# A change to a kernel

A Trainium2 kernel in raw Bass. Each change is traced through the code before it is run; then its result is given, and at the end why.

## The inputs

The reference program's inputs, by name, type and shape:

~~~text
r_dense_features: float32 [2048, 128]
ids: int32 [2048, 26]
tbl_0: float32 [1000, 128]
tbl_1: float32 [12500, 128]
tbl_2: float32 [12500, 128]
tbl_3: float32 [125000, 128]
tbl_4: float32 [1000, 128]
tbl_5: float32 [1250, 128]
tbl_6: float32 [1000, 128]
tbl_7: float32 [1000, 128]
tbl_8: float32 [1250, 128]
tbl_9: float32 [1000, 128]
tbl_10: float32 [1000, 128]
tbl_11: float32 [1250, 128]
tbl_12: float32 [12500, 128]
tbl_13: float32 [1250, 128]
tbl_14: float32 [1250, 128]
tbl_15: float32 [1000, 128]
tbl_16: float32 [1250, 128]
tbl_17: float32 [1000, 128]
tbl_18: float32 [12500, 128]
tbl_19: float32 [1000, 128]
tbl_20: float32 [12500, 128]
tbl_21: float32 [1250, 128]
tbl_22: float32 [1000, 128]
tbl_23: float32 [1250, 128]
tbl_24: float32 [12500, 128]
tbl_25: float32 [12500, 128]
W_top1: float32 [607, 512]
b_top1: float32 [512]
W_top2: float32 [512, 256]
b_top2: float32 [256]
W_top3: float32 [256, 1]
~~~

## The kernel

This version passes the check below. Parts that the changes do not touch are left out, as marked.

~~~python
from contextlib import ExitStack
import numpy as np
import concourse.bass as bass
from concourse import mybir
BATCH, FEATS, DIM = 2048, 26, 128
HID1, HID2 = 512, 256
ONEHOT = [4, 6, 7, 9, 10, 15, 17, 19, 22]
VECS = FEATS + 1
PAIRS = VECS * (VECS - 1) // 2
KT, KP = 3, 126
GATHERED = [f for f in range(FEATS) if f not in ONEHOT]
TILES = 16
P = 128
LATE_SPLIT = 3
FIRST_ORDER = list(range(len(ONEHOT) - LATE_SPLIT, len(ONEHOT))) + list(range(len(ONEHOT) - LATE_SPLIT))
def pair_blocks():
    blocks, at = [], 0
    for c0, n in [(0, 2)] + [(c, 3) for c in range(2, VECS - 1, 3)]:
        width = max(c0 + n, 3)
        blocks.append((c0, n, width, at))
        at += n * width
    assert at == KT * KP
    return blocks
def order():
    return [f + 1 for f in GATHERED] + [f + 1 for f in ONEHOT] + [0]
def place(v):
    return order().index(v)
def pair_row(u, v):
    u, v = min(u, v), max(u, v)
    if u == 0:
        return P + v - 1
    return P + FEATS + (u - 1) * FEATS - u * (u - 1) // 2 + v - u - 1
def build(nc, dense_t, ids, ids_t, tables, weights, y):
    fp32, fp32r, i32 = mybir.dt.float32, mybir.dt.float32r, mybir.dt.int32
    ALU, ACT = mybir.AluOpType, mybir.ActivationFunctionType
    TD = 2
    STEPS = TILES // TD
    DS = TD * P
    RP = 125
    NH, NG = len(ONEHOT), len(GATHERED)
    CH = [tables[f].shape[0] // RP for f in ONEHOT]
    CH_AT = [sum(CH[:n]) for n in range(NH)]
    CH_MAX = max(CH)
    assert all(tables[f].shape[0] == RP * c and c % 2 == 0 for f, c in zip(ONEHOT, CH))
    PER = 2
    PACKS = PER * NH
    HP = PACKS // TD
    PW = CH_MAX // PER
    TWO = 2
    PAIRED = PER * TWO
    SPREADS = STEPS * NH // TWO
    RING = 6
    RAWS = 5
    SPLIT_AT_FIRST = NH - LATE_SPLIT
    PARTS = 2
    FG = 4
    GROUPS = (NG + FG - 1) // FG
    M1, M2 = HID1 // P, HID2 // P
    GC = VECS - 1
    HALF = 16
    BL = 32
    ROWS_AT_FIRST = {3: 0, 6: 1, 9: 2, 12: 3, 13: 4}
    ROWS_AFTER = {2: 0, 4: 1, 5: 2, 7: 3, 8: 4}
    TURN_AFTER = RING + 1
    LATE_LAYER1_AFTER = 3
    PAIRS_AFTER = 6
    X_AFTER = 7
    LATE_LOW_AT = {2 * n: SPLIT_AT_FIRST + n for n in range(LATE_SPLIT)}
    SUM_AFTER = 5
    VEC_USES = GROUPS + 2
    STEP_USES = TD + M1 + M2 + 1
    def table_at(d, q):
        return q if d else FIRST_ORDER[q]
    def rows_at(tile, j):
        return VEC_USES * tile + j
    def gram_at(tile, h):
        return VEC_USES * tile + GROUPS + h
    def turn_at(tile):
        d = tile // TD
        if d == STEPS - 1:
            return last_layer1_at(M1) + 1 if tile % TD else STEP_USES * d
        return STEP_USES * d + 1 if tile % TD else max(STEP_USES * d - M2 - 1, 0)
    def layer1_at(d, m):
        return STEP_USES * d + TD + m
    def layer2_at(d, m):
        return STEP_USES * (d + 1) - M2 + m - (d == STEPS - 2)
    def layer3_at(d):
        return STEP_USES * (d + 1) - (d == STEPS - 2)
    def last_layer1_at(m):
        return STEP_USES * (STEPS - 1) + 1 + m
    def last_layer2_at(t, m):
        return last_layer1_at(M1) + (t * (M2 + 2) + m if t else 2 * m)
    def last_layer3_at(t):
        return last_layer2_at(1, M2) if t else last_layer2_at(1, 0) - 1
    def group(j):
        return GATHERED[FG * j:FG * (j + 1)]
    ids_v = ids.rearrange("(p t) f -> p t f", t=TILES)
    ctx = ExitStack()
    with ctx:
        def sb(name, shape, dt=fp32):
            return ctx.enter_context(nc.sbuf_tensor(name, shape, dt))
        def bank(name):
            return ctx.enter_context(nc.psum_tensor(name, [P, 512], fp32))
        def sem(name):
            return ctx.enter_context(nc.semaphore(name))
        ids_all = sb("ids_all", [P, TILES, FEATS], i32)
        rows = sb("rows", [P, TD, NG, DIM])
        xT = sb("xT", [P, 2, DS])
        vecT = sb("vecT", [P, 2, DS, VECS])
        parts = sb("parts", [RP, PARTS, sum(CH), DIM], fp32r)
        onehot = sb("onehot", [RP, RING, PW, DS], fp32r)
        idsT = sb("idsT", [P, TWO * DS], fp32r)
        ids_i = vecT[:, 0, 0:(TWO * DS + VECS - 1) // VECS, :].rearrange("k s v -> k (s v)")[:, 0:TWO * DS].bitcast(i32)
        lines = sb("lines", [97, 2 * DS])
        y_quad = [lines[32 * q:32 * q + 1, :] for q in range(STEPS // 2)]
        pick = sb("pick", [P, SPREADS], fp32r)
        ident = sb("ident", [P, P])
        heights = sorted(set(CH))
        row_i = {c: sb(f"row_i{c}", [RP, c], i32) for c in heights}
        row_f = {c: sb(f"row_f{c}", [RP, c]) for c in heights}
        late_len = max(TD * KT * KP + KT * DS + 2 * BL * GC + (M1 + M2) * DS, RAWS * CH_MAX * DIM)
        late = sb("late", [P, late_len])
        raw = [late[0:RP, n * CH_MAX * DIM:(n + 1) * CH_MAX * DIM] for n in range(RAWS)]
        at = 0
        def late_view(n):
            nonlocal at
            at += n
            return late[:, at - n:at]
# ... lines 129 to 134 left out
        w_all = sb("w_all", [P, weights.shape[1] - HID1])
# ... lines 136 to 138 left out
        w2_at = (1 + KT) * HID1
        w2_sb = w_all[:, w2_at:w2_at + M1 * HID2].rearrange("p (k n) -> p k n", k=M1)
        small = w2_at + M1 * HID2
        w3_sb = w_all[:, small:small + M2]
        b1_sb = w_all[:, small + M2:small + M2 + M1]
        b2_sb = w_all[:, small + M2 + M1:small + 2 * M2 + M1]
        uncut = [w_all[0:RP, n * CH_MAX * DIM:(n + 1) * CH_MAX * DIM] for n in range(LATE_SPLIT)]
        def part(k, n):
            return parts[:, k, CH_AT[n]:CH_AT[n] + CH[n], :].rearrange("p c d -> p (c d)")
        vec_bank = [bank(f"vec_bank{n}") for n in range(2)]
        work = ctx.enter_context(nc.psum_tensor("work", [P, 2, 512], fp32))
        work_bank = [work[:, n, :] for n in range(2)]
        whole = work[0:RP, :, :].rearrange("p n m -> p (n m)")
        sum_bank = [bank(f"sum_bank{n}") for n in range(2)]
# ... lines 153 to 156 left out
        whole_loaded = [sem(f"whole_loaded{n}") for n in range(LATE_SPLIT)]
        whole_copied = sem("whole_copied")
# ... lines 159 to 161 left out
        gathered = [[sem(f"gathered{t}_{n}") for n in range(GROUPS)] for t in range(TD)]
# ... lines 163 to 165 left out
        high_set, low_set = sem("high_set"), sem("low_set")
        w1x_summed = sem("w1x_summed")
        vec_filled, vec_drained = sem("vec_filled"), sem("vec_drained")
        work_filled, work_drained = sem("work_filled"), sem("work_drained")
        last_filled, last_drained = sem("last_filled"), sem("last_drained")
        sum_drained = sem("sum_drained")
        id_filled = sem("id_filled")
        x_copied = sem("x_copied")
# ... lines 174 to 178 left out
        def _(sp):
            sp.dma_start(ids_all[:], ids_v).then_inc(ids_loaded, 16)
            sp.dma_start(ids_i, ids_t).then_inc(ids_t_loaded, 16)
            def load_table(n, dst, loaded):
                src = tables[ONEHOT[n]].rearrange("(p c) d -> p (c d)", c=CH[n])
                sp.dma_start(dst[0:120, :], src[0:120, :]).then_inc(loaded, 16)
                sp.dma_start(dst[120:RP, :], src[120:RP, :]).then_inc(loaded, 16)
            def load_x(d):
                if d >= 2:
                    sp.wait_ge(work_filled, layer1_at(d - 2, M1 - 1) + 1)
                sp.dma_start(xT[:, d % 2, :], dense_t[:, d * DS:(d + 1) * DS]).then_inc(x_loaded[d % 2], 16)
            for n in range(LATE_SPLIT):
                load_table(SPLIT_AT_FIRST + n, uncut[n], whole_loaded[n])
            for n in range(SPLIT_AT_FIRST):
                if n >= RAWS:
                    sp.wait_ge(low_set, n - RAWS + 1)
                load_table(n, raw[n % RAWS][:, 0:CH[n] * DIM], raw_loaded[n])
            load_x(0)
            load_x(1)
            sp.wait_ge(low_set, NH)
            sp.dma_start(w_all[:], weights[:, HID1:]).then_inc(weights_loaded, 16)
            sp.dma_start(w1x2, weights[:, 0:HID1]).then_inc(w1x2_loaded, 16)
            for d in range(2, STEPS):
                load_x(d)
            for q in range(STEPS // 2):
                d = 2 * q + 1
                sp.wait_ge(work_drained, (layer3_at(d) if d < STEPS - 1 else last_layer3_at(TD - 1)) + 1)
                sp.dma_start(y.rearrange("(p q t) o -> q p (t o)", p=P, q=STEPS // 2)[q:q + 1],
                             y_quad[q].rearrange("o (p t) -> o p t", p=P)).then_inc(y_stored, 16)
            sp.wait_ge(y_stored, 16 * (STEPS // 2))
        @block.gpsimd
        def _(pool):
            nc.gpsimd.memset(ident[:], 0.0).then_inc(ident_zero, 1)
            for c in heights:
                nc.gpsimd.iota(row_i[c][:], pattern=[[1, c]], base=0, channel_multiplier=c
                               ).then_inc(rows_numbered, 1)
            pool.wait_ge(ident_zero, 1)
            nc.gpsimd.affine_select(out=ident[:], in_=ident[:], compare_op=ALU.not_equal, fill=1.0, base=0,
                                    pattern=[[-1, P]], channel_multiplier=1).then_inc(ident_set, 1)
            pool.wait_ge(ids_loaded, 16)
            for tile in range(TILES):
                for j in range(GROUPS):
                    if tile >= TD:
                        pool.wait_ge(vec_filled, rows_at(tile - TD, j) + 1)
                    for n, f in enumerate(group(j)):
                        nc.gpsimd.indirect_dma_start(
                            rows[:, tile % TD, FG * j + n, :], None, tables[f],
                            bass.IndirectOffsetOnAxis(ids_all[:, tile, f:f + 1], 0)
                        ).then_inc(gathered[tile % TD][j], 16)
        @block.vector
        def _(dve):
            dve.wait_ge(rows_numbered, len(heights))
            for c in heights:
                nc.vector.tensor_copy(row_f[c][:], row_i[c][:]).then_inc(row_f_set, 1)
            def set_low(n):
                dve.wait_ge(raw_loaded[n], 32)
                dve.wait_ge(high_set, n + 1)
                nc.vector.tensor_tensor(part(1, n), raw[n % RAWS][:, 0:CH[n] * DIM], part(0, n).bitcast(fp32),
                                        ALU.subtract).then_inc(low_set, 1)
            def set_late_low(n):
                dve.wait_ge(high_set, n + 1)
                dve.wait_ge(whole_copied, n - SPLIT_AT_FIRST + 1)
                nc.vector.tensor_tensor(part(1, n), whole[:, 0:CH[n] * DIM], part(0, n).bitcast(fp32),
                                        ALU.subtract).then_inc(low_set, 1)
            def set_pack(d, p):
                n = table_at(d, p // PER)
                width = CH[n] // PER
                c0 = (p % PER) * width
                use = PACKS * d + p
                pair, half = (NH * d + p // PER) // TWO, (NH * d + p // PER) % TWO
                if use % PAIRED == 0:
                    dve.wait_ge(id_filled, pair + 1)
                if use >= RING:
                    dve.wait_ge(pack_done, use - RING + 1)
                numbers = row_f[CH[n]][:, c0:c0 + width]
                got = id_bank[pair % 2][0:RP, half * DS:(half + 1) * DS]
                nc.vector.tensor_tensor(
                    onehot[:, use % RING, 0:width, :],
                    bass.AP(got.tensor, got.offset, [got.ap[0], [0, width], [1, DS]]),
                    bass.AP(numbers.tensor, numbers.offset, [numbers.ap[0], [1, width], [0, DS]]),
                    ALU.is_equal).then_inc(pack_set, 1)
            def turn(tile):
                dve.wait_ge(vec_drained, gram_at(tile, 1) + 1)
                if tile:
                    dve.wait_ge(pairs_set, tile)
                nc.vector.transpose(turned.rearrange("p c i -> p (c i)"),
                                    dots.rearrange("p i c -> p c i")).then_inc(tile_turned, 1)
                if tile >= TD:
                    dve.wait_ge(work_filled, turn_at(tile - TD) + 1)
                dve.wait_ge(tile_turned, tile + 1)
                for c0, n, width, m0 in pair_blocks():
                    last = nc.vector.tensor_copy(
                        pairs[:, tile % TD, m0:m0 + n * width].rearrange("p (c i) -> p c i", i=width),
                        turned[:, c0:c0 + n, 0:width])
                last.then_inc(pairs_set, 1)
            dve.wait_ge(ident_set, 1)
            nc.vector.tensor_copy(pick[:], ident[:, 0:SPREADS]).then_inc(pick_set, 1)
            dve.wait_ge(ids_t_loaded, 16)
            nc.vector.tensor_copy(idsT[:], ids_i).then_inc(ids_cast, 1)
            dve.wait_ge(row_f_set, len(heights))
            for q in range(NH):
                for p in range(PER * q, PER * (q + 1)):
                    set_pack(0, p)
                if table_at(0, q) < SPLIT_AT_FIRST:
                    set_low(table_at(0, q))
            for tile in range(TILES):
                d, t = tile // TD, tile % TD
                for k in range(HP):
                    if tile == 0 and k in LATE_LOW_AT:
                        set_late_low(LATE_LOW_AT[k])
                    if d + 1 < STEPS:
                        set_pack(d + 1, HP * t + k)
                    if k == TURN_AFTER:
                        turn(tile)
                    if tile == 1 and k == SUM_AFTER:
                        dve.wait_ge(weights_loaded, 16)
                        dve.wait_ge(w1x2_loaded, 16)
                        nc.vector.tensor_tensor(w1x, w1x, w1x2, ALU.add).then_inc(w1x_summed, 1)
        @block.scalar
        def _(act):
            def set_high(n):
                act.wait_ge(raw_loaded[n], 32)
                nc.scalar.copy(part(0, n), raw[n % RAWS][:, 0:CH[n] * DIM]).then_inc(high_set, 1)
            def set_late_high(n):
                act.wait_ge(whole_loaded[n - SPLIT_AT_FIRST], 32)
                nc.scalar.copy(part(0, n), uncut[n - SPLIT_AT_FIRST]).then_inc(high_set, 1)
            def copy_whole(n):
                if n > SPLIT_AT_FIRST:
                    act.wait_ge(low_set, n)
                nc.scalar.copy(whole[:, 0:CH[n] * DIM], uncut[n - SPLIT_AT_FIRST]).then_inc(whole_copied, 1)
            def copy_x(d):
                act.wait_ge(x_loaded[d % 2], 16 * (d // 2 + 1))
                if d >= 2:
                    act.wait_ge(vec_filled, gram_at(TD * (d - 2) + TD - 1, 1) + 1)
                nc.scalar.copy(vecT[:, d % 2, :, place(0)], xT[:, d % 2, :]).then_inc(x_copied, 1)
            def drain_sum(d, q):
                use, n = NH * d + q, table_at(d, q)
                if q == 0 and d >= 2:
                    act.wait_ge(vec_filled, gram_at(TD * (d - 2) + TD - 1, 1) + 1)
                act.wait_ge(pack_done, PER * use + PER)
                nc.scalar.copy(vecT[:, d % 2, :, place(ONEHOT[n] + 1)], sum_bank[use % 2][:, 0:DS]
                               ).then_inc(sum_drained, 1)
            def drain_rows(tile, j):
                use = rows_at(tile, j)
                d, t = tile // TD, tile % TD
                n = len(group(j))
                spot = place(group(j)[0] + 1)
                act.wait_ge(vec_filled, use + 1)
                nc.scalar.copy(vecT[:, d % 2, t * P:(t + 1) * P, spot:spot + n].rearrange("d s v -> d v s"),
                               vec_bank[use % 2][:, 0:n * P].rearrange("d (v s) -> d v s", s=P)
                               ).then_inc(vec_drained, 1)
            def drain_gram(tile, h):
                use = gram_at(tile, h)
                if h == 0 and tile:
                    act.wait_ge(tile_turned, tile)
                act.wait_ge(vec_filled, use + 1)
                nc.scalar.copy(dots[:, h * HALF:(h + 1) * HALF, :],
                               vec_bank[use % 2][:, 0:HALF * GC].rearrange("p (i f) -> p i f", f=GC)
                               ).then_inc(vec_drained, 1)
            def drain_pairs(tile):
                use = turn_at(tile)
                act.wait_ge(work_filled, use + 1)
                nc.scalar.copy(pairsT[0:KP, :, tile % TD * P:(tile % TD + 1) * P],
                               work_bank[use % 2][0:KP, 0:KT * P].rearrange("m (b s) -> m b s", b=KT)
                               ).then_inc(work_drained, 1)
            def drain_unit(use, h, m, b, s0, ns):
                if use == layer1_at(0, 0):
                    act.wait_ge(weights_loaded, 16)
                act.wait_ge(work_filled, use + 1)
                nc.scalar.activation(h[:, m, s0:s0 + ns], work_bank[use % 2][:, 0:ns], ACT.Relu,
                                     bias=b[:, m:m + 1]).then_inc(work_drained, 1)
            def drain_layer1(d, m):
                drain_unit(layer1_at(d, m), h1, m, b1_sb, 0, DS)
            def drain_layer2(d, m):
                drain_unit(layer2_at(d, m), h2, m, b2_sb, 0, DS)
            def drain_y(use, d, t0, nt):
                act.wait_ge(work_filled, use + 1)
                at_t = d % 2 * TD + t0
                nc.scalar.copy(y_quad[d // 2].rearrange("o (p t) -> o t p", p=P)[:, at_t:at_t + nt, :],
                               work_bank[use % 2][0:1, 0:nt * P].rearrange("o (t p) -> o t p", t=nt)
                               ).then_inc(work_drained, 1)
            for p in range(PACKS):
                if p % PER == 0 and 1 <= p // PER <= SPLIT_AT_FIRST:
                    set_high(p // PER - 1)
                if p == PER * (NH - 2):
                    set_late_high(SPLIT_AT_FIRST)
                    copy_whole(SPLIT_AT_FIRST)
                if p == PER * (NH - 1):
                    set_late_high(SPLIT_AT_FIRST + 1)
                if p % PER == PER - 1:
                    drain_sum(0, p // PER)
                if p == PACKS // 2:
                    copy_x(0)
                if p in ROWS_AT_FIRST:
                    drain_rows(0, ROWS_AT_FIRST[p])
            copy_whole(SPLIT_AT_FIRST + 1)
            def drain_table(d, p):
                if d < STEPS and p % PER == PER - 1:
                    drain_sum(d, p // PER)
            for tile in range(TILES - 2):
                d, t = tile // TD, tile % TD
                for h in range(2):
                    drain_gram(tile, h)
                    if t == 0 and d:
                        drain_layer1(d - 1, 1 + h)
                    if t == 1 and d and h == 0:
                        drain_layer2(d - 1, 1)
                    if t == 1 and d and h == 1:
                        drain_y(layer3_at(d - 1), d - 1, 0, TD)
                    drain_table(d + 1, HP * t + h)
                    if tile == 0 and h + 2 < LATE_SPLIT:
                        copy_whole(SPLIT_AT_FIRST + h + 2)
                        set_late_high(SPLIT_AT_FIRST + h + 2)
                for k in range(2, HP):
                    drain_table(d + 1, HP * t + k)
                    if k in ROWS_AFTER:
                        drain_rows(tile + 1, ROWS_AFTER[k])
                    if t == 0 and d and k == LATE_LAYER1_AFTER:
                        drain_layer1(d - 1, M1 - 1)
                    if k == PAIRS_AFTER:
                        drain_pairs(tile)
# ... lines 400 to 405 left out
            def drain_last1(m):
                drain_unit(last_layer1_at(m), h1, m, b1_sb, 0, P)
            def drain_last2(t, m):
                drain_unit(last_layer2_at(t, m), h2, m, b2_sb, t * P, P)
            def drain_last_y(t):
                drain_y(last_layer3_at(t), STEPS - 1, t, 1)
# ... lines 412 to 422 left out
            drain_pairs(TILES - 2)
            drain_rows(TILES - 1, 2)
            drain_rows(TILES - 1, 3)
            drain_last1(0)
            drain_rows(TILES - 1, 4)
            drain_last1(1)
            drain_gram(TILES - 1, 0)
            drain_last1(2)
# ... lines 431 to 435 left out
            for m in range(M1):
                act.wait_ge(last_filled, m + 1)
                nc.scalar.activation(h1[:, m, P:DS], last_bank[m][:, 0:P], ACT.Relu, bias=b1_sb[:, m:m + 1]
                                     ).then_inc(last_drained, 1)
# ... lines 440 to 444 left out
        def _(pe):
            def spread_ids(pair):
                if pair >= SPREADS:
                    return
                if pair >= 2:
                    pe.wait_ge(pack_set, PAIRED * (pair - 1))
                row = pick[:, pair:pair + 1]
                nc.tensor.matmul(id_bank[pair % 2][:], bass.AP(row.tensor, row.offset, [row.ap[0], [0, P]]),
                                 idsT[:], start=True, stop=True).then_inc(id_filled, 1)
            def lookup(d, p):
                q = p // PER
                n = table_at(d, q)
                width = CH[n] // PER
                c0 = (p % PER) * width
                use, into = PACKS * d + p, NH * d + q
                at_once = d == 0 and n >= SPLIT_AT_FIRST
                if p % PER == 0 and at_once:
                    pe.wait_ge(whole_loaded[n - SPLIT_AT_FIRST], 32)
                elif p % PER == 0 and (d == 0 or d == 1 and n >= SPLIT_AT_FIRST):
                    pe.wait_ge(high_set, n + 1)
                    pe.wait_ge(low_set, n + 1)
                if p % PER == 0 and into >= 2:
                    pe.wait_ge(sum_drained, into - 1)
                pe.wait_ge(pack_set, use + 1)
                for c in range(width):
                    first, final = p % PER == 0 and c == 0, p % PER == PER - 1 and c == width - 1
                    into_sum, hot = sum_bank[into % 2][:, 0:DS], onehot[:, use % RING, c, :]
                    if at_once:
                        last = nc.tensor.matmul(into_sum, uncut[n - SPLIT_AT_FIRST][:, (c0 + c) * DIM:(c0 + c + 1) * DIM],
                                                hot.bitcast(fp32), start=first, stop=final)
                        continue
                    for k in range(PARTS):
                        last = nc.tensor.matmul(into_sum, parts[:, k, CH_AT[n] + c0 + c, :], hot,
                                                start=first and k == 0, stop=final and k == PARTS - 1)
                last.then_inc(pack_done, 1)
            def free_vec(use):
                if use >= 2:
                    pe.wait_ge(vec_drained, use - 1)
            def transpose_rows(tile, j):
                into = rows_at(tile, j)
                pe.wait_ge(gathered[tile % TD][j], 16 * len(group(j)) * (tile // TD + 1))
                free_vec(into)
                for n in range(len(group(j))):
                    last = nc.tensor.transpose(vec_bank[into % 2][:, n * P:(n + 1) * P],
                                               rows[:, tile % TD, FG * j + n, :], ident[:])
                last.then_inc(vec_filled, 1)
            def gram(tile, h):
                into = gram_at(tile, h)
                d, t = tile // TD, tile % TD
                if h == 0:
                    pe.wait_ge(sum_drained, NH * (d + 1))
                    pe.wait_ge(x_copied, d + 1)
                    pe.wait_ge(vec_drained, rows_at(tile, GROUPS - 1) + 1)
                free_vec(into)
                for i in range(HALF):
                    for j in range(4):
                        s = t * P + BL * j + h * HALF + i
                        last = nc.tensor.matmul(vec_bank[into % 2][BL * j:BL * j + GC, i * GC:(i + 1) * GC],
                                                vecT[:, d % 2, s, 0:GC], vecT[:, d % 2, s, 1:VECS],
                                                start=True, stop=True)
                last.then_inc(vec_filled, 1)
            def free_work(use):
                if use >= 2:
                    pe.wait_ge(work_drained, use - 1)
            def transpose_pairs(tile):
                use = turn_at(tile)
                pe.wait_ge(pairs_set, tile + 1)
                free_work(use)
                for b in range(KT):
                    last = nc.tensor.transpose(work_bank[use % 2][0:KP, b * P:(b + 1) * P],
                                               pairs[:, tile % TD, b * KP:(b + 1) * KP], ident[:])
                last.then_inc(work_filled, 1)
            def unit1(use, d, m, s0, ns):
                free_work(use)
                cols, out = slice(m * P, (m + 1) * P), work_bank[use % 2][:, 0:ns]
                nc.tensor.matmul(out, w1x[:, cols], xT[:, d % 2, s0:s0 + ns], start=True, stop=False)
                if m == 0:
                    pe.wait_ge(work_drained, use)
                for b in range(KT):
                    last = nc.tensor.matmul(out, w1p[:, b, cols], pairsT[0:KP, b, s0:s0 + ns],
                                            start=False, stop=(b == KT - 1))
                last.then_inc(work_filled, 1)
            def unit2(use, m, s0, ns):
                free_work(use)
                if m == 0:
                    pe.wait_ge(work_drained, use)
                for b in range(M1):
                    last = nc.tensor.matmul(work_bank[use % 2][:, 0:ns], w2_sb[:, b, m * P:(m + 1) * P],
                                            h1[:, b, s0:s0 + ns], start=(b == 0), stop=(b == M1 - 1))
                last.then_inc(work_filled, 1)
            def unit3(use, s0, ns):
                pe.wait_ge(work_drained, use)
                for b in range(M2):
                    last = nc.tensor.matmul(work_bank[use % 2][0:1, 0:ns], w3_sb[:, b:b + 1], h2[:, b, s0:s0 + ns],
                                            start=(b == 0), stop=(b == M2 - 1))
                last.then_inc(work_filled, 1)
            def layer1(d, m):
                unit1(layer1_at(d, m), d, m, 0, DS)
            def layer2(d, m):
                unit2(layer2_at(d, m), m, 0, DS)
            def layer3(d):
                unit3(layer3_at(d), 0, DS)
            def table_step(d, p):
                if d == STEPS:
                    return
                if (PACKS * d + p) % PAIRED == PAIRED - 1:
                    spread_ids((NH * d + p // PER) // TWO + 2)
                lookup(d, p)
            pe.wait_ge(pick_set, 1)
            pe.wait_ge(ids_cast, 1)
            spread_ids(0)
            spread_ids(1)
            pe.wait_ge(ident_set, 1)
            for p in range(PACKS):
                table_step(0, p)
                if p in ROWS_AT_FIRST:
                    transpose_rows(0, ROWS_AT_FIRST[p])
            for tile in range(TILES - 2):
                d, t = tile // TD, tile % TD
                for h in range(2):
                    gram(tile, h)
                    if t == 0 and d:
                        layer1(d - 1, 1 + h)
                    if t == 1 and d and h == 0:
                        layer2(d - 1, 1)
                    if t == 1 and d and h == 1:
                        layer3(d - 1)
                    table_step(d + 1, HP * t + h)
                for k in range(2, HP):
                    table_step(d + 1, HP * t + k)
                    if k in ROWS_AFTER:
                        transpose_rows(tile + 1, ROWS_AFTER[k])
                    if t == 0 and d and k == LATE_LAYER1_AFTER:
                        layer1(d - 1, M1 - 1)
                    if k == PAIRS_AFTER:
                        transpose_pairs(tile)
                if t == 0 and d:
                    layer2(d - 1, 0)
                if t == 1:
                    if d == 0:
                        pe.wait_ge(w1x_summed, 1)
                    layer1(d, 0)
            def last1(m):
                unit1(last_layer1_at(m), STEPS - 1, m, 0, P)
            def last2(t, m, drained, first):
                use = last_layer2_at(t, m)
                free_work(use)
                for b in range(M1):
                    if m == 0:
                        pe.wait_ge(drained, first + b + 1)
                    last = nc.tensor.matmul(work_bank[use % 2][:, 0:P], w2_sb[:, b, m * P:(m + 1) * P],
                                            h1[:, b, t * P:(t + 1) * P], start=(b == 0), stop=(b == M1 - 1))
                last.then_inc(work_filled, 1)
            def last3(t):
                use = last_layer3_at(t)
                free_work(use)
                for b in range(M2):
                    pe.wait_ge(work_drained, last_layer2_at(t, b) + 1)
                    last = nc.tensor.matmul(work_bank[use % 2][0:1, 0:P], w3_sb[:, b:b + 1],
                                            h2[:, b, t * P:(t + 1) * P], start=(b == 0), stop=(b == M2 - 1))
                last.then_inc(work_filled, 1)
# ... lines 606 to 617 left out
            transpose_rows(TILES - 1, 2)
            transpose_rows(TILES - 1, 3)
            last1(0)
            transpose_rows(TILES - 1, 4)
            last1(1)
            gram(TILES - 1, 0)
            last1(2)
# ... lines 625 to 631 left out
            last2(0, 1, work_drained, last_layer1_at(0))
            pe.wait_ge(work_drained, turn_at(TILES - 1) + 1)
            for m in range(M1):
                for b in range(KT):
# ... lines 636 to 642 left out
def kernel(**inputs):
# ... lines 644 to 647 left out
    def add(name, a):
        a = np.ascontiguousarray(a)
        arrays[f"in_{name}"] = a
        aps[name] = nc.dram_tensor(f"in_{name}", a.shape, mybir.dt.from_np(a.dtype), kind="ExternalInput").ap()
    dense, ids = np.asarray(inputs["r_dense_features"]), np.asarray(inputs["ids"])
    add("dense_t", dense.reshape(P, TILES, DIM).transpose(2, 1, 0).reshape(DIM, BATCH))
    add("ids", ids)
    ids_t = ids.reshape(P, TILES // 2, 2, FEATS)[..., ONEHOT].transpose(1, 3, 2, 0)
    ids_t = np.concatenate([ids_t[0:1][:, FIRST_ORDER], ids_t[1:]])
    ids_t = ids_t.reshape(TILES // 2 * len(ONEHOT) // 2, 4 * P)
    add("ids_t", np.concatenate([ids_t, np.zeros((P - ids_t.shape[0], 4 * P), ids_t.dtype)]))
    for f in range(FEATS):
        add(f"tbl_{f}", inputs[f"tbl_{f}"])
    w1, w2, w3 = (np.asarray(inputs[f"W_top{n}"]) for n in (1, 2, 3))
    by_pair = np.zeros((KT * KP, HID1), w1.dtype)
    for c0, n, width, m0 in pair_blocks():
# ... lines 664 to 673 left out
    y = nc.dram_tensor("out_y", (BATCH, 1), mybir.dt.float32, kind="ExternalOutput").ap()
# ... lines 675 to 677 left out
~~~

## The check

Each version is built for the chip and then run in the instruction-level simulator with its race detector on. The run must end, and the outputs must be finite and agree with the reference within bounds. A version can fail by a data race, a semaphore race, a deadlock, NaN or inf, wrong values, a read of memory that it has not written, or a refusal by the build. The simulator fills memory that was never written with NaN and refuses most reads of bytes that still belong to an earlier tile.

## Change 1, to the kernel above

~~~diff
--- before.py
+++ after.py
@@ -8,11 +8,20 @@
 VECS = FEATS + 1
 PAIRS = VECS * (VECS - 1) // 2
 KT, KP = 3, 126
-GATHERED = [f for f in range(FEATS) if f not in ONEHOT]
+SOMETIMES = 0
+GATHERED = [f for f in range(FEATS) if f not in ONEHOT and f != SOMETIMES] + [SOMETIMES]
 TILES = 16
 P = 128
-LATE_SPLIT = 3
-FIRST_ORDER = list(range(len(ONEHOT) - LATE_SPLIT, len(ONEHOT))) + list(range(len(ONEHOT) - LATE_SPLIT))
+STEPS = TILES // 2
+LOOKED_UP = ONEHOT + [SOMETIMES]
+TEN_STEPS = [3, 5, 7]
+LATE_SPLIT = 4
+SPLIT_AT_FIRST = len(LOOKED_UP) - LATE_SPLIT
+def step_tables(d):
+    always = list(range(len(ONEHOT)))
+    if d == 0:
+        return always[SPLIT_AT_FIRST:] + always[:SPLIT_AT_FIRST]
+    return always + ([len(ONEHOT)] if d in TEN_STEPS else [])
 def pair_blocks():
     blocks, at = [], 0
     for c0, n in [(0, 2)] + [(c, 3) for c in range(2, VECS - 1, 3)]:
@@ -34,27 +43,26 @@
     fp32, fp32r, i32 = mybir.dt.float32, mybir.dt.float32r, mybir.dt.int32
     ALU, ACT = mybir.AluOpType, mybir.ActivationFunctionType
     TD = 2
-    STEPS = TILES // TD
+    SLOTS = 3
     DS = TD * P
     RP = 125
-    NH, NG = len(ONEHOT), len(GATHERED)
-    CH = [tables[f].shape[0] // RP for f in ONEHOT]
-    CH_AT = [sum(CH[:n]) for n in range(NH)]
+    NT, NG = len(LOOKED_UP), len(GATHERED)
+    CH = [tables[f].shape[0] // RP for f in LOOKED_UP]
+    CH_AT = [sum(CH[:n]) for n in range(NT)]
     CH_MAX = max(CH)
-    assert all(tables[f].shape[0] == RP * c and c % 2 == 0 for f, c in zip(ONEHOT, CH))
+    assert all(tables[f].shape[0] == RP * c and c % 2 == 0 for f, c in zip(LOOKED_UP, CH))
     PER = 2
-    PACKS = PER * NH
-    HP = PACKS // TD
+    NH = [len(step_tables(d)) for d in range(STEPS)]
     PW = CH_MAX // PER
     TWO = 2
     PAIRED = PER * TWO
-    SPREADS = STEPS * NH // TWO
+    SPREADS = -(-sum(NH) // TWO)
     RING = 6
-    RAWS = 5
-    SPLIT_AT_FIRST = NH - LATE_SPLIT
+    RAWS = 4
     PARTS = 2
     FG = 4
     GROUPS = (NG + FG - 1) // FG
+    assert FG * (GROUPS - 1) == NG - 1
     M1, M2 = HID1 // P, HID2 // P
     GC = VECS - 1
     HALF = 16
@@ -67,14 +75,25 @@
     X_AFTER = 7
     LATE_LOW_AT = {2 * n: SPLIT_AT_FIRST + n for n in range(LATE_SPLIT)}
     SUM_AFTER = 5
-    VEC_USES = GROUPS + 2
     STEP_USES = TD + M1 + M2 + 1
     def table_at(d, q):
-        return q if d else FIRST_ORDER[q]
+        return step_tables(d)[q]
+    def sum_at(d, q):
+        return sum(NH[:d]) + q
+    def pack_at(d, p):
+        return PER * sum_at(d, 0) + p
+    def half_packs(d):
+        return PER * NH[d] // TD if d < STEPS else PER * NH[0] // TD
+    def groups(tile):
+        return GROUPS - (tile // TD in TEN_STEPS)
     def rows_at(tile, j):
-        return VEC_USES * tile + j
+        return sum(groups(n) + 2 for n in range(tile)) + j
     def gram_at(tile, h):
-        return VEC_USES * tile + GROUPS + h
+        return rows_at(tile, groups(tile)) + h
+    def same_rows(tile, j):
+        return [n for n in range(tile % TD, tile, TD) if j < groups(n)]
+    def slot(tile):
+        return tile % SLOTS
     def turn_at(tile):
         d = tile // TD
         if d == STEPS - 1:
@@ -103,10 +122,13 @@
             return ctx.enter_context(nc.psum_tensor(name, [P, 512], fp32))
         def sem(name):
             return ctx.enter_context(nc.semaphore(name))
+        def step_vec(d, v):
+            first, second = (vecT[:, slot(TD * d + t), :, v:v + 1] for t in range(TD))
+            return bass.AP(first.tensor, first.offset, [first.ap[0], [second.offset - first.offset, TD], [VECS, P]])
         ids_all = sb("ids_all", [P, TILES, FEATS], i32)
         rows = sb("rows", [P, TD, NG, DIM])
         xT = sb("xT", [P, 2, DS])
-        vecT = sb("vecT", [P, 2, DS, VECS])
+        vecT = sb("vecT", [P, SLOTS, P, VECS])
         parts = sb("parts", [RP, PARTS, sum(CH), DIM], fp32r)
         onehot = sb("onehot", [RP, RING, PW, DS], fp32r)
         idsT = sb("idsT", [P, TWO * DS], fp32r)
@@ -118,7 +140,7 @@
         heights = sorted(set(CH))
         row_i = {c: sb(f"row_i{c}", [RP, c], i32) for c in heights}
         row_f = {c: sb(f"row_f{c}", [RP, c]) for c in heights}
-        late_len = max(TD * KT * KP + KT * DS + 2 * BL * GC + (M1 + M2) * DS, RAWS * CH_MAX * DIM)
+        late_len = max(TD * KT * KP + KT * DS + 2 * BL * GC + (M1 + M2) * DS, (RAWS + 1) * CH_MAX * DIM)
         late = sb("late", [P, late_len])
         raw = [late[0:RP, n * CH_MAX * DIM:(n + 1) * CH_MAX * DIM] for n in range(RAWS)]
         at = 0
@@ -142,7 +164,8 @@
         w3_sb = w_all[:, small:small + M2]
         b1_sb = w_all[:, small + M2:small + M2 + M1]
         b2_sb = w_all[:, small + M2 + M1:small + 2 * M2 + M1]
-        uncut = [w_all[0:RP, n * CH_MAX * DIM:(n + 1) * CH_MAX * DIM] for n in range(LATE_SPLIT)]
+        uncut = [w_all[0:RP, n * CH_MAX * DIM:(n + 1) * CH_MAX * DIM] for n in range(LATE_SPLIT - 1)]
+        uncut.append(late[0:RP, RAWS * CH_MAX * DIM:(RAWS + 1) * CH_MAX * DIM])
         def part(k, n):
             return parts[:, k, CH_AT[n]:CH_AT[n] + CH[n], :].rearrange("p c d -> p (c d)")
         vec_bank = [bank(f"vec_bank{n}") for n in range(2)]
@@ -180,22 +203,24 @@
             sp.dma_start(ids_all[:], ids_v).then_inc(ids_loaded, 16)
             sp.dma_start(ids_i, ids_t).then_inc(ids_t_loaded, 16)
             def load_table(n, dst, loaded):
-                src = tables[ONEHOT[n]].rearrange("(p c) d -> p (c d)", c=CH[n])
+                src = tables[LOOKED_UP[n]].rearrange("(p c) d -> p (c d)", c=CH[n])
                 sp.dma_start(dst[0:120, :], src[0:120, :]).then_inc(loaded, 16)
                 sp.dma_start(dst[120:RP, :], src[120:RP, :]).then_inc(loaded, 16)
             def load_x(d):
                 if d >= 2:
                     sp.wait_ge(work_filled, layer1_at(d - 2, M1 - 1) + 1)
                 sp.dma_start(xT[:, d % 2, :], dense_t[:, d * DS:(d + 1) * DS]).then_inc(x_loaded[d % 2], 16)
-            for n in range(LATE_SPLIT):
+            for n in range(LATE_SPLIT - 1):
                 load_table(SPLIT_AT_FIRST + n, uncut[n], whole_loaded[n])
             for n in range(SPLIT_AT_FIRST):
                 if n >= RAWS:
                     sp.wait_ge(low_set, n - RAWS + 1)
                 load_table(n, raw[n % RAWS][:, 0:CH[n] * DIM], raw_loaded[n])
-            load_x(0)
+                if n == RAWS - 1:
+                    load_x(0)
+            load_table(NT - 1, uncut[LATE_SPLIT - 1], whole_loaded[LATE_SPLIT - 1])
             load_x(1)
-            sp.wait_ge(low_set, NH)
+            sp.wait_ge(low_set, NT)
             sp.dma_start(w_all[:], weights[:, HID1:]).then_inc(weights_loaded, 16)
             sp.dma_start(w1x2, weights[:, 0:HID1]).then_inc(w1x2_loaded, 16)
             for d in range(2, STEPS):
@@ -217,9 +242,9 @@
                                     pattern=[[-1, P]], channel_multiplier=1).then_inc(ident_set, 1)
             pool.wait_ge(ids_loaded, 16)
             for tile in range(TILES):
-                for j in range(GROUPS):
+                for j in range(groups(tile)):
                     if tile >= TD:
-                        pool.wait_ge(vec_filled, rows_at(tile - TD, j) + 1)
+                        pool.wait_ge(vec_filled, rows_at(same_rows(tile, j)[-1], j) + 1)
                     for n, f in enumerate(group(j)):
                         nc.gpsimd.indirect_dma_start(
                             rows[:, tile % TD, FG * j + n, :], None, tables[f],
@@ -244,8 +269,8 @@
                 n = table_at(d, p // PER)
                 width = CH[n] // PER
                 c0 = (p % PER) * width
-                use = PACKS * d + p
-                pair, half = (NH * d + p // PER) // TWO, (NH * d + p // PER) % TWO
+                use = pack_at(d, p)
+                pair, half = sum_at(d, p // PER) // TWO, sum_at(d, p // PER) % TWO
                 if use % PAIRED == 0:
                     dve.wait_ge(id_filled, pair + 1)
                 if use >= RING:
@@ -276,18 +301,18 @@
             dve.wait_ge(ids_t_loaded, 16)
             nc.vector.tensor_copy(idsT[:], ids_i).then_inc(ids_cast, 1)
             dve.wait_ge(row_f_set, len(heights))
-            for q in range(NH):
+            for q in range(NH[0]):
                 for p in range(PER * q, PER * (q + 1)):
                     set_pack(0, p)
                 if table_at(0, q) < SPLIT_AT_FIRST:
                     set_low(table_at(0, q))
             for tile in range(TILES):
                 d, t = tile // TD, tile % TD
-                for k in range(HP):
+                for k in range(half_packs(d + 1)):
                     if tile == 0 and k in LATE_LOW_AT:
                         set_late_low(LATE_LOW_AT[k])
                     if d + 1 < STEPS:
-                        set_pack(d + 1, HP * t + k)
+                        set_pack(d + 1, half_packs(d + 1) * t + k)
                     if k == TURN_AFTER:
                         turn(tile)
                     if tile == 1 and k == SUM_AFTER:
@@ -305,26 +330,26 @@
             def copy_whole(n):
                 if n > SPLIT_AT_FIRST:
                     act.wait_ge(low_set, n)
+                act.wait_ge(whole_loaded[n - SPLIT_AT_FIRST], 32)
                 nc.scalar.copy(whole[:, 0:CH[n] * DIM], uncut[n - SPLIT_AT_FIRST]).then_inc(whole_copied, 1)
             def copy_x(d):
                 act.wait_ge(x_loaded[d % 2], 16 * (d // 2 + 1))
-                if d >= 2:
-                    act.wait_ge(vec_filled, gram_at(TD * (d - 2) + TD - 1, 1) + 1)
-                nc.scalar.copy(vecT[:, d % 2, :, place(0)], xT[:, d % 2, :]).then_inc(x_copied, 1)
+                if d:
+                    act.wait_ge(vec_filled, gram_at(TD * (d - 1), 1) + 1)
+                nc.scalar.copy(step_vec(d, place(0)), xT[:, d % 2, :].rearrange("p (t s) -> p t s", t=TD)).then_inc(x_copied, 1)
             def drain_sum(d, q):
-                use, n = NH * d + q, table_at(d, q)
-                if q == 0 and d >= 2:
-                    act.wait_ge(vec_filled, gram_at(TD * (d - 2) + TD - 1, 1) + 1)
+                use, n = sum_at(d, q), table_at(d, q)
+                if q == 0 and d:
+                    act.wait_ge(vec_filled, gram_at(TD * (d - 1), 1) + 1)
                 act.wait_ge(pack_done, PER * use + PER)
-                nc.scalar.copy(vecT[:, d % 2, :, place(ONEHOT[n] + 1)], sum_bank[use % 2][:, 0:DS]
-                               ).then_inc(sum_drained, 1)
+                nc.scalar.copy(step_vec(d, place(LOOKED_UP[n] + 1)),
+                               sum_bank[use % 2][:, 0:DS].rearrange("p (t s) -> p t s", t=TD)).then_inc(sum_drained, 1)
             def drain_rows(tile, j):
                 use = rows_at(tile, j)
-                d, t = tile // TD, tile % TD
                 n = len(group(j))
                 spot = place(group(j)[0] + 1)
                 act.wait_ge(vec_filled, use + 1)
-                nc.scalar.copy(vecT[:, d % 2, t * P:(t + 1) * P, spot:spot + n].rearrange("d s v -> d v s"),
+                nc.scalar.copy(vecT[:, slot(tile), :, spot:spot + n].rearrange("d s v -> d v s"),
                                vec_bank[use % 2][:, 0:n * P].rearrange("d (v s) -> d v s", s=P)
                                ).then_inc(vec_drained, 1)
             def drain_gram(tile, h):
@@ -357,17 +382,17 @@
                 nc.scalar.copy(y_quad[d // 2].rearrange("o (p t) -> o t p", p=P)[:, at_t:at_t + nt, :],
                                work_bank[use % 2][0:1, 0:nt * P].rearrange("o (t p) -> o t p", t=nt)
                                ).then_inc(work_drained, 1)
-            for p in range(PACKS):
+            for p in range(PER * NH[0]):
                 if p % PER == 0 and 1 <= p // PER <= SPLIT_AT_FIRST:
                     set_high(p // PER - 1)
-                if p == PER * (NH - 2):
+                if p == PER * (NH[0] - 2):
                     set_late_high(SPLIT_AT_FIRST)
                     copy_whole(SPLIT_AT_FIRST)
-                if p == PER * (NH - 1):
+                if p == PER * (NH[0] - 1):
                     set_late_high(SPLIT_AT_FIRST + 1)
                 if p % PER == PER - 1:
                     drain_sum(0, p // PER)
-                if p == PACKS // 2:
+                if p == NH[0]:
                     copy_x(0)
                 if p in ROWS_AT_FIRST:
                     drain_rows(0, ROWS_AT_FIRST[p])
@@ -385,13 +410,13 @@
                         drain_layer2(d - 1, 1)
                     if t == 1 and d and h == 1:
                         drain_y(layer3_at(d - 1), d - 1, 0, TD)
-                    drain_table(d + 1, HP * t + h)
+                    drain_table(d + 1, half_packs(d + 1) * t + h)
                     if tile == 0 and h + 2 < LATE_SPLIT:
                         copy_whole(SPLIT_AT_FIRST + h + 2)
                         set_late_high(SPLIT_AT_FIRST + h + 2)
-                for k in range(2, HP):
-                    drain_table(d + 1, HP * t + k)
-                    if k in ROWS_AFTER:
+                for k in range(2, half_packs(d + 1)):
+                    drain_table(d + 1, half_packs(d + 1) * t + k)
+                    if k in ROWS_AFTER and ROWS_AFTER[k] < groups(tile + 1):
                         drain_rows(tile + 1, ROWS_AFTER[k])
                     if t == 0 and d and k == LATE_LAYER1_AFTER:
                         drain_layer1(d - 1, M1 - 1)
@@ -424,7 +449,8 @@
             drain_rows(TILES - 1, 2)
             drain_rows(TILES - 1, 3)
             drain_last1(0)
-            drain_rows(TILES - 1, 4)
+            if groups(TILES - 1) == GROUPS:
+                drain_rows(TILES - 1, 4)
             drain_last1(1)
             drain_gram(TILES - 1, 0)
             drain_last1(2)
@@ -456,11 +482,11 @@
                 n = table_at(d, q)
                 width = CH[n] // PER
                 c0 = (p % PER) * width
-                use, into = PACKS * d + p, NH * d + q
+                use, into = pack_at(d, p), sum_at(d, q)
                 at_once = d == 0 and n >= SPLIT_AT_FIRST
                 if p % PER == 0 and at_once:
                     pe.wait_ge(whole_loaded[n - SPLIT_AT_FIRST], 32)
-                elif p % PER == 0 and (d == 0 or d == 1 and n >= SPLIT_AT_FIRST):
+                elif p % PER == 0 and (d == 0 or d == 1 and n >= SPLIT_AT_FIRST or d == TEN_STEPS[0] and n == NT - 1):
                     pe.wait_ge(high_set, n + 1)
                     pe.wait_ge(low_set, n + 1)
                 if p % PER == 0 and into >= 2:
@@ -482,7 +508,7 @@
                     pe.wait_ge(vec_drained, use - 1)
             def transpose_rows(tile, j):
                 into = rows_at(tile, j)
-                pe.wait_ge(gathered[tile % TD][j], 16 * len(group(j)) * (tile // TD + 1))
+                pe.wait_ge(gathered[tile % TD][j], 16 * len(group(j)) * (len(same_rows(tile, j)) + 1))
                 free_vec(into)
                 for n in range(len(group(j))):
                     last = nc.tensor.transpose(vec_bank[into % 2][:, n * P:(n + 1) * P],
@@ -490,17 +516,16 @@
                 last.then_inc(vec_filled, 1)
             def gram(tile, h):
                 into = gram_at(tile, h)
-                d, t = tile // TD, tile % TD
                 if h == 0:
-                    pe.wait_ge(sum_drained, NH * (d + 1))
-                    pe.wait_ge(x_copied, d + 1)
-                    pe.wait_ge(vec_drained, rows_at(tile, GROUPS - 1) + 1)
+                    pe.wait_ge(sum_drained, sum_at(tile // TD + 1, 0))
+                    pe.wait_ge(x_copied, tile // TD + 1)
+                    pe.wait_ge(vec_drained, rows_at(tile, groups(tile) - 1) + 1)
                 free_vec(into)
                 for i in range(HALF):
                     for j in range(4):
-                        s = t * P + BL * j + h * HALF + i
+                        s = BL * j + h * HALF + i
                         last = nc.tensor.matmul(vec_bank[into % 2][BL * j:BL * j + GC, i * GC:(i + 1) * GC],
-                                                vecT[:, d % 2, s, 0:GC], vecT[:, d % 2, s, 1:VECS],
+                                                vecT[:, slot(tile), s, 0:GC], vecT[:, slot(tile), s, 1:VECS],
                                                 start=True, stop=True)
                 last.then_inc(vec_filled, 1)
             def free_work(use):
@@ -547,15 +572,15 @@
             def table_step(d, p):
                 if d == STEPS:
                     return
-                if (PACKS * d + p) % PAIRED == PAIRED - 1:
-                    spread_ids((NH * d + p // PER) // TWO + 2)
+                if pack_at(d, p) % PAIRED == PAIRED - 1:
+                    spread_ids(sum_at(d, p // PER) // TWO + 2)
                 lookup(d, p)
             pe.wait_ge(pick_set, 1)
             pe.wait_ge(ids_cast, 1)
             spread_ids(0)
             spread_ids(1)
             pe.wait_ge(ident_set, 1)
-            for p in range(PACKS):
+            for p in range(PER * NH[0]):
                 table_step(0, p)
                 if p in ROWS_AT_FIRST:
                     transpose_rows(0, ROWS_AT_FIRST[p])
@@ -569,10 +594,10 @@
                         layer2(d - 1, 1)
                     if t == 1 and d and h == 1:
                         layer3(d - 1)
-                    table_step(d + 1, HP * t + h)
-                for k in range(2, HP):
-                    table_step(d + 1, HP * t + k)
-                    if k in ROWS_AFTER:
+                    table_step(d + 1, half_packs(d + 1) * t + h)
+                for k in range(2, half_packs(d + 1)):
+                    table_step(d + 1, half_packs(d + 1) * t + k)
+                    if k in ROWS_AFTER and ROWS_AFTER[k] < groups(tile + 1):
                         transpose_rows(tile + 1, ROWS_AFTER[k])
                     if t == 0 and d and k == LATE_LAYER1_AFTER:
                         layer1(d - 1, M1 - 1)
@@ -618,7 +643,8 @@
             transpose_rows(TILES - 1, 2)
             transpose_rows(TILES - 1, 3)
             last1(0)
-            transpose_rows(TILES - 1, 4)
+            if groups(TILES - 1) == GROUPS:
+                transpose_rows(TILES - 1, 4)
             last1(1)
             gram(TILES - 1, 0)
             last1(2)
@@ -652,9 +678,9 @@
     dense, ids = np.asarray(inputs["r_dense_features"]), np.asarray(inputs["ids"])
     add("dense_t", dense.reshape(P, TILES, DIM).transpose(2, 1, 0).reshape(DIM, BATCH))
     add("ids", ids)
-    ids_t = ids.reshape(P, TILES // 2, 2, FEATS)[..., ONEHOT].transpose(1, 3, 2, 0)
-    ids_t = np.concatenate([ids_t[0:1][:, FIRST_ORDER], ids_t[1:]])
-    ids_t = ids_t.reshape(TILES // 2 * len(ONEHOT) // 2, 4 * P)
+    by_table = ids.reshape(P, STEPS, 2, FEATS)[..., LOOKED_UP].transpose(1, 3, 2, 0)
+    ids_t = np.concatenate([by_table[d, step_tables(d)].reshape(-1, 2 * P) for d in range(STEPS)])
+    ids_t = np.concatenate([ids_t, np.zeros((len(ids_t) % 2, 2 * P), ids_t.dtype)]).reshape(-1, 4 * P)
     add("ids_t", np.concatenate([ids_t, np.zeros((P - ids_t.shape[0], 4 * P), ids_t.dtype)]))
     for f in range(FEATS):
         add(f"tbl_{f}", inputs[f"tbl_{f}"])
~~~

### Trace

1. Diff, in order.
 - Constants: feature 0 moves to the end of `GATHERED`, `LOOKED_UP` has ten tables, steps 3, 5 and 7 look up ten. `LATE_SPLIT` is 4.
 - `build`: `NH` becomes a list, `RAWS` 4, `SLOTS` 3. New index helpers `sum_at`, `pack_at`, `half_packs`, `groups`, `same_rows`, `slot`.
 - `vecT` is now `[P, 3, P, VECS]`, with the new access pattern `step_vec`.
 - `late_len` uses `RAWS + 1`; `uncut[3]` lies in `late`.
 - SP: `load_x(0)` moves, a load of table 9 is added, the weights wait for `NT`.
 - Pool: the gather count and the reuse wait change.
 - DVE and ACT: indices, waits on `vec_filled`, a `whole_loaded` wait in `copy_whole`.
 - PE: indices, gather counts, gram slots, a wait for table 9 at step 3.
 - Host: `ids_t` is built per step.

2. Counts. `NH` = [9,9,9,10,9,10,9,10], total 75; `sum_at(d,0)` = 0, 9, 18, 27, 37, 46, 56, 65. `SPREADS` = 38. The host makes 75 rows of 256, adds one, and folds them to 38 rows of 512, in the order of `step_tables`. The alias `ids_i` takes 38 samples of slot 0: 38·27 = 1026 elements, cut to 1024, and 38 fits within 128. `SPLIT_AT_FIRST` is 10−4 = 6, the same as 9−3 before. Step 0 order is 6,7,8,0..5. The host and device orders agree.

3. Do the id pairs keep up? Pack 143 has residue 3 and calls `spread_ids(35+2)`, pair 37, the last. It waits `pack_set` ≥ 144, so pack 143 is set; DVE needs only `pack_done` ≥ 138 and `id_filled` ≥ 36 for that. Packs 148 and 149 then read half 0 of pair 37. The padded half is never used. Closed.

4. Start-up. Is there a cycle with four raw buffers? SP loads 0..3, then n=4 waits `low_set` ≥ 1 and n=5 waits ≥ 2. DVE reaches `set_low(0)` after pack 7, which needs `pack_done` ≥ 2, supplied by table 6. ACT does `set_high(0)` at p=2 and needs raw 4 only at p=10. Before that it drains tables 6, 7, 8, 0 and 1, all from raw 0 and 1. `raw[0]` is rewritten after `set_low(0)`, which itself waited for `high_set` ≥ 1. No cycle and no overwrite.

5. Late tables. High order on ACT: 0..5 for p=2..12, 6 at p=14, 7 at p=16, then 8 and 9 in tile 0. Whole copies: 6, 7 (low ≥ 7), 8 (low ≥ 8), 9 (low ≥ 9). DVE in tile 0: low 6 at k=0, 7 at k=2, 8 at k=4, 9 at k=6, inside `half_packs(1)` = 9. Before `copy_whole(9)` ACT has `drain_sum(1,0)`, waiting `pack_done` ≥ 20 and `vec_filled` for gram(0,1). PE issues gram(0,1) before pack 19 completes, and DVE has set packs 18 and 19 before k=2. DVE waits `whole_copied` ≥ 4 at k=6 with packs up to 23 set. Every chain moves forward.

6. Does table 9's extra use of `whole` meet `transpose_pairs(0)` in the same PSUM banks? The latter waits `pairs_set` ≥ 1, which comes from `turn(0)` at k=7, behind `set_late_low(9)` at k=6 on DVE. The Trainium skill describes VectorE as strict FIFO. There is also `set_pack` between them. `turn` itself waits on semaphores. Bank ownership is handed over in order.

7. Is `uncut[3]` safe in `late`? `whole` is 1024 wide and three uncut tables fit `w_all` of 3080 words, consistent with `CH_MAX` = 8; then `uncut[3]` is words 4096..5120. ACT reads it after both `drain_gram(0,·)` writes to `dots`. The views, in the order of the size expression, are pairs 756, pairsT 768, turned and dots 1664, ending at 3188; h1 and h2 end at 4724. So `dots` lies below 4096 and only h1/h2 overlap. These need layer 1, behind the weights, behind `low_set` ≥ 10, behind both ACT reads. The view lines are left out, so this rests on the expression's order; a remaining risk.

8. Weights and `w1x2`: their load waits `low_set` ≥ 10, after all late copies. The place of `w1x2` is left out. Parts grow by at most 8 KiB, assuming eight chunks; `vecT` shrinks from 55296 to 41472 bytes, so space falls.

9. Three slots of `vecT`. Step d's looked-up and x columns go to tiles 2d and 2d+1, whose slots held tiles 2d−3 and 2d−2. The wait is `gram_at(2(d-1),1)+1`. For d=1: slots 2 and 0, waits gram(0,1); tile 1's slot 1 is untouched. PE issues that gram before the first finished sum, so no cycle. `drain_rows(tile+1)` replaces tile−2, whose gram PE had finished before the transpose that ACT waits for. For d=7: tiles 14, 15 go to slots 2 and 0, held by 11 and 12, and wait gram(12,1). Ordered.

10. Is `step_vec` a legal operand? Dimension 0 is the partition, then [±, 2], [27, 128]. For d=0 the step is 3456 elements; for d=1 it is −6912. Both fit the 16-bit step field. The Trainium skill states a measured backward step on VectorE reads; for ScalarE writes it does not say, yet gives dimension 0 as the only special one. Endpoints for d=1 are slots 2 and 0, inside the tensor. The source `p (t s)` has the same shape [128,2,128]. No printed rule refuses it, although negative steps remain less certain.

11. Column 16: `place(1)` = 16 in all cases. In steps 3, 5, 7, `drain_sum(d,9)` writes it; otherwise group 4, with one feature, does. Gram waits `sum_at(d+1,0)`, 37 for d=3, which includes the tenth, and `rows_at(tile,3)+1` for the groups. Every gram column has a writer.

12. Gathers. For j=4: tile 6 skips; tile 8 has `same_rows` [0,2,4], so Pool waits for tile 4's transpose and PE waits 16·1·4 = 64, matching four increments. For j<4, tile 8 waits 16·4·5 = 320. No later increment can meet an earlier wait.

13. Vector bank sequence: PE and ACT apply the same `< groups(tile + 1)` test, and tile 15 has four groups, so both skip its group 4. Fill and drain order match. `half_packs(8)` = 9, so `turn` at k=7 still runs for tiles 14 and 15. With ten, k=0..9 covers packs 0..9 and 10..19. The first table-9 lookup, at step 3, waits high and low ≥ 10. Left-out tail lines may name altered scalars; not shown.

14. Weighing: no fault follows from the printed lines. The riskiest accesses are the backward-stepping writes of `step_vec`, closed for ordering by the wait on `gram_at(TD * (d - 1), 1) + 1`, and `uncut[3]` in `late`, closed by the weights wait `low_set` ≥ `NT` before h1 is written. The forecast is a pass.

Verdict before the run: it passes the check (chance of passing: 82 in 100).

### Result

The version passed the check. It also gave the right result on a Trainium2 chip.

## Why change 1 passed

A near version failed with a data race:

~~~text
RaceCondition: Single-core race (core 0)
READ(late) without proper synchronization with prior op WRITE(late) that updates whole_loaded3 to 16, but this READ only waited on whole_loaded3 >= 0. The prior op is SDMA packets on HWDGE queue of SP (qSPDynamicHW) engines 0,1,2,3,4,5,6,7,8,9,10,11,12,13,14 (#21 on engine 0).
Prior Instruction I-75 :  SP DMACopy out=[dt.float32@late_set+4096:[[5120, 120], [1, 1024]]] in=[dt.float32@in_tbl_0_set:[[1024, 120], [1, 1024]]] queue=qSPDynamicHW mode=Copy oob_is_err=True cce_op=AluOpType.bypass single_packet=False ant_dge_precooked=True  update:S[whole_loaded3]+=16
[cut]
~~~

From that version to this one:

~~~diff
--- before.py
+++ after.py
@@ -331,4 +331,5 @@
                 if n > SPLIT_AT_FIRST:
                     act.wait_ge(low_set, n)
+                act.wait_ge(whole_loaded[n - SPLIT_AT_FIRST], 32)
                 nc.scalar.copy(whole[:, 0:CH[n] * DIM], uncut[n - SPLIT_AT_FIRST]).then_inc(whole_copied, 1)
             def copy_x(d):
~~~

The weakest place is ACT's first read of table 9. In tile 0, `copy_whole(SPLIT_AT_FIRST + h + 2)` runs before `set_late_high` of the same table, which holds the other ACT wait on that load.

For table 8 the order was already safe. `drain_sum(0, 2)` waits on `pack_done`, and PE raises that only after its `at_once` wait on `whole_loaded[2]`. For tables 6 and 7, `set_late_high` comes before the copy. Table 9 is not in `step_tables(0)`, so no lookup or drained sum covers it. `act.wait_ge(low_set, n)` with n = 9 counts only the splits of tables 0 to 8.

The added `act.wait_ge(whole_loaded[n - SPLIT_AT_FIRST], 32)` closes this. It asks for 32 because `load_table` issues two DMAs of 16 each.

The near version differs only in lacking that line. Its message names I-75, the 120-partition DMA from `in_tbl_0` to `late` offset 4096, width 1024. That is `uncut[3]`, with rows of 5120. It also names a READ that had waited on `whole_loaded3 >= 0`. The reader's id is cut; it is likely the ACT copy in `copy_whole(9)`.

The deciding rule comes from the message and the code: a read of DMA-written bytes that nothing else orders after the load needs a wait for that load's full count. The Trainium skill agrees that only the full increment means the data has landed.

The trace in hindsight. No step decided the risk that the near version exposes. Step 1 lists the `whole_loaded` wait, but step 5 tests the late copies only for progress, and step 14 names `uncut[3]` as risky only for its later overwrite by h1, not for ACT's read of the load.

Step 2 is false: "38 samples of slot 0: 38·27 = 1026 elements, cut to 1024". `TWO * DS` is 512, so there are 19 samples, 513 elements, cut to 512.

Step 4 is false: "all from raw 0 and 1". Drained tables 6, 7 and 8 come from `uncut` in `w_all`; only 0 and 1 come from raw buffers.

Step 7 rested on left-out view lines, and step 13 left the tail open. The result settles these for this build, and the backward step of −6912 from step 10 ran in the simulator and gave right results on the chip.

To carry over. When a table is added to a load-and-split path but left out of the first step's lookups, check that each engine reading its buffer waits for the full load count itself or is covered through another semaphore chain. Earlier tables may have been covered only through the lookup's semaphore chain.
